# A change to a kernel

A Trainium2 kernel in Tile. Each change is traced through the code before it is run; then its result is given, and at the end why.

## The inputs

From the reference program:

~~~python
kernel_name = 'mk_adaln_attn_ffn_d1_seqx_r4_c9ca4f'
~~~

The reference program's inputs, by name, type and shape:

~~~text
x: float32 [4, 512, 512]
fside_BxSxS_0: float32 [4, 512, 512]
cond_512: float32 [4, 128]
L0_cond_w: float32 [512]
L0_cond_u: float32 [512]
L0_attn_ln1_g: float32 [512]
L0_attn_ln1_b: float32 [512]
L0_attn_ln2_g: float32 [512]
L0_attn_ln2_b: float32 [512]
L0_attn_tm_w: float32 [512]
L0_attn_tm_u: float32 [512]
L0_attn_tm_mu_r: float32 [512]
L0_attn_tm_mu_k: float32 [512]
L0_attn_tm_mu_v: float32 [512]
L0_attn_tm_Wr: float32 [512, 512]
L0_attn_tm_Wk: float32 [512, 512]
L0_attn_tm_Wv: float32 [512, 512]
L0_attn_tm_Wout: float32 [512, 512]
L0_attn_cm_mu_r: float32 [512]
L0_attn_cm_mu_k: float32 [512]
L0_attn_cm_Wr: float32 [512, 512]
L0_attn_cm_Wk: float32 [512, 512]
L0_attn_cm_Wv: float32 [512, 512]
L0_cond2_w: float32 [512]
L0_cond2_u: float32 [512]
L0_ffn_gate_w: float32 [32, 512]
L0_ffn_gate_bias: float32 [32]
L0_ffn_fc1_w: float32 [256, 512]
L0_ffn_fc2_w: float32 [512, 256]
L0_ffn_w1: float32 [32, 256, 256]
L0_ffn_w2: float32 [32, 256, 256]
L0_ffn_shared_up_w: float32 [1024, 512]
L0_ffn_shared_down_w: float32 [512, 1024]
~~~

## The kernel

This version passes the check below.

~~~python
import math
from contextlib import ExitStack
import concourse.bass as bass
import concourse.tile as tile
from concourse import mybir
from concourse._compat import with_exitstack
from concourse.masks import make_identity, make_upper_triangular
F32 = mybir.dt.float32
AF = mybir.ActivationFunctionType
ALU = mybir.AluOpType
AX = mybir.AxisListType
P = 128
B = 4
T = 512
C = 512
NC = C // P
E = 32
G = 4
EG = E // G
NT = T // P
BIG = 3.0e38
K = 8
NI = B * NT
ROWS = B * T
REGION = ROWS + P
PAIRS = 80
MIXED = 16
WIDTH = 256 + E + 1
SUMS = 4
EXP30 = math.exp(30.0)
UNIT = NC * T
VECS = [
    "L0_cond_w", "L0_cond_u", "L0_cond2_w", "L0_cond2_u",
    "L0_attn_ln1_g", "L0_attn_ln1_b", "L0_attn_ln2_g", "L0_attn_ln2_b", "L0_attn_tm_u",
    "L0_attn_tm_mu_r", "L0_attn_tm_mu_k", "L0_attn_tm_mu_v", "L0_attn_cm_mu_r", "L0_attn_cm_mu_k",
]
@with_exitstack
def model_kernel(ctx: ExitStack, tc: tile.TileContext, a: dict, out: bass.AP):
    nc = tc.nc
    const = ctx.enter_context(tc.tile_pool(name="const", bufs=1))
    keep = ctx.enter_context(tc.tile_pool(name="keep", bufs=1))
    dram = ctx.enter_context(tc.tile_pool(name="dram", bufs=1, space=bass.MemoryType.DRAM))
    big = keep.tile([P, 16 * UNIT], F32, tag="big", name="big")
    def views(first, n, count):
        o = first * UNIT
        return [big[:, o + i * n : o + (i + 1) * n] for i in range(count)]
    class Ring:
        def __init__(self, all_views):
            self.all, self.i = all_views, -1
        def __call__(self):
            self.i += 1
            return self.all[self.i % len(self.all)]
    def chunked(v, n=NC):
        return v.rearrange("p (c t) -> p c t", c=n)
    done = [None]
    def product(dst, lhs, rhs, n):
        for k in range(n):
            done[0] = nc.tensor.matmul(dst, lhsT=lhs(k), rhs=rhs(k), start=(k == 0), stop=(k == n - 1))
    ab = ctx.enter_context(ExitStack())
    psum = ab.enter_context(tc.tile_pool(name="psum", bufs=4, space=bass.MemoryType.PSUM))
    cpool = ab.enter_context(tc.tile_pool(name="cpool", bufs=1))
    bp = ab.enter_context(tc.tile_pool(name="bpool", bufs=1))
    def acc_tile():
        return psum.tile([P, 2, T], F32, tag="ps", name="ps")
    used = 0
    def ring(n, count, chunks=None):
        nonlocal used
        vs = [big[:, used + i * n : used + (i + 1) * n] for i in range(count)]
        used += n * count
        return Ring([chunked(v, chunks) for v in vs] if chunks else vs)
    y_ring = ring(UNIT, 3, NC)
    w_ring = ring(UNIT, 3, NC)
    m_ring = ring(UNIT, 3, NC)
    d_ring = ring(UNIT, 2, NC)
    g_ring = ring(UNIT, 1, NC)
    r_ring = ring(2 * T, 2, 2)
    h_ring = ring(UNIT, 1, NC)
    z_ring = ring(UNIT, 1, NC)
    z_ring.all.append(cpool.tile([P, NC, T], F32, tag="z", name="z"))
    step_rings = {"fnum": ring(T, 2), "euv": ring(T, 1)}
    assert used <= 16 * UNIT
    lat_ring = Ring([cpool.tile([P, NT, WIDTH], F32, tag=f"lat{i}", name="lat") for i in range(2)])
    side = cpool.tile([P, 10 * T], F32, tag="side", name="side")
    at = 0
    for tag, n, count in (("ekx", 2 * T, 2), ("k", T, 2), ("fden", T, 2), ("eu", T, 1), ("inv", T, 1)):
        step_rings[tag] = Ring([side[:, at + i * n : at + (i + 1) * n] for i in range(count)])
        at += n * count
    step_rings["k"].all += ring(T, 1).all
    assert used <= 16 * UNIT
    zero = z_ring.all[0].rearrange("p c t -> p (c t)")
    z_again = {0: y_ring.all[1], 1: y_ring.all[2], 2: y_ring.all[1]}
    sh_own = bp.tile([P, NC, T], F32, tag="sh", name="sh")
    shs = [[sh_own, chunked(views(13, UNIT, 1)[0])], [sh_own, chunked(side[:, :UNIT])]]
    halves_at = [views(9, 2 * T, 4), views(9, 2 * T, 1) + [side[:, UNIT + i * 2 * T : UNIT + (i + 1) * 2 * T] for i in range(3)]]
    bases = [[[chunked(v, 2) for v in vs[:2]], [chunked(v, 2) for v in vs[2:]]] for vs in halves_at]
    ET = mybir.EngineType
    written = ctx.enter_context(ExitStack())
    written.enter_context(tc.manual_schedule(engines={ET.PE, ET.SP, ET.DVE, ET.Activation}))
    first_k = step_rings["k"]()
    nc.sync.dma_start(first_k, a["side"][0, 0])
    vec = const.tile([P, len(VECS) * NC], F32, tag="vec", name="vec")
    nc.sync.dma_start(vec, a["vecs"])
    temb = const.tile([B, P], F32, tag="temb", name="temb")
    nc.sync.dma_start(temb, a["cond"])
    first_y = y_ring()
    for h in range(2):
        nc.sync.dma_start(
            first_y[:, 2 * h : 2 * h + 2, :], a["x"][0, 2 * h : 2 * h + 2].rearrange("c p t -> p c t")
        )
    ones = const.tile([P, P], F32, tag="ones", name="ones")
    nc.vector.memset(ones, 1.0)
    ident = const.tile([P, P], F32, tag="ident", name="ident")
    make_identity(nc, ident)
    def exps():
        nc.scalar.preload_act_table_set("natural_log_exp_and_others")
    exps()
    def col(name, c):
        i = VECS.index(name) * NC + c
        return vec[:, i : i + 1]
    def cols(name):
        i = VECS.index(name) * NC
        return vec[:, i : i + NC]
    ews = {}
    for cond in ("L0_cond", "L0_cond2"):
        ew = ews[cond] = const.tile([P, NC], F32, tag=cond + "ew", name="ew")
        nc.scalar.activation(ew, cols(cond + "_w"), AF.Exp)
        nc.scalar.activation(ew, ew, AF.Exp, scale=-1.0)
    tm_ub = const.tile([P, NC], F32, tag="tm_ub", name="tm_ub")
    nc.gpsimd.tensor_scalar(tm_ub, cols("L0_attn_tm_u"), math.log(1e8), None, ALU.add)
    own_g, prior_g, own_b = {}, {}, {}
    for which, mus in (("ln1", ("tm_mu_k", "tm_mu_v", "tm_mu_r")), ("ln2", ("cm_mu_k", "cm_mu_r"))):
        for mu in mus:
            own_g[mu] = const.tile([P, NC], F32, tag=mu + "g", name="own_g")
            prior_g[mu] = const.tile([P, NC], F32, tag=mu + "p", name="prior_g")
            own_b[mu] = const.tile([P, NC], F32, tag=mu + "b", name="own_b")
            m, g, b = (cols("L0_attn_" + n) for n in (mu, which + "_g", which + "_b"))
            nc.gpsimd.tensor_tensor(own_g[mu], m, g, ALU.mult)
            nc.gpsimd.tensor_tensor(own_b[mu], m, b, ALU.mult)
            nc.gpsimd.tensor_scalar(prior_g[mu], m, -1.0, 1.0, ALU.mult, ALU.add)
            nc.gpsimd.tensor_tensor(prior_g[mu], prior_g[mu], g, ALU.mult)
    def time_factor():
        tsum = const.tile([B, 1], F32, tag="tsum", name="tsum")
        nc.vector.tensor_reduce(tsum, temb, axis=AX.X, op=ALU.add)
        diagonal = const.tile([B, B], F32, tag="diagonal", name="diagonal")
        nc.vector.tensor_scalar(diagonal, ident[:B, :B], tsum, None, ALU.mult)
        ps = acc_tile()
        nc.tensor.matmul(ps[:, 0, :B], lhsT=ones[:B, :], rhs=diagonal, start=True, stop=True)
        tf = const.tile([P, B], F32, tag="tf", name="tf")
        nc.scalar.activation(tf, ps[:, 0, :B], AF.Sigmoid)
        tf_decay = const.tile([P, B], F32, tag="tf_decay", name="tf_decay")
        nc.vector.tensor_scalar(tf_decay, tf, 0.5, 0.5, ALU.mult, ALU.add)
        for cond, ew in ews.items():
            dec = decays[cond] = const.tile([P, B, NC], F32, tag=cond + "decay", name="decay")
            nc.vector.tensor_tensor(
                dec, ew.unsqueeze(1).to_broadcast([P, B, NC]), tf_decay.unsqueeze(2).to_broadcast([P, B, NC]), ALU.mult
            )
            rests[cond] = const.tile([P, B, NC], F32, tag=cond + "rest", name="rest")
            less = const.tile([P, B, NC], F32, tag=cond + "less", name="less")
            nc.vector.tensor_scalar(less, dec, -1.0, 1.0, ALU.mult, ALU.add)
            nc.vector.scalar_tensor_tensor(rests[cond], dec, 1.0, less, ALU.add, ALU.mult)
        nc.vector.tensor_scalar(tf_neg, tf, -0.2, -0.8, ALU.mult, ALU.add)
    decays, rests = {}, {}
    tf_neg = const.tile([P, B], F32, tag="tf_neg", name="tf_neg")
    eps = const.tile([P, 1], F32, tag="eps", name="eps")
    nc.vector.memset(eps, 1e-5)
    mean_w = const.tile([P, P], F32, tag="mean_w", name="mean_w")
    nc.vector.memset(mean_w, 1.0 / C)
    tiny = const.tile([P, 1], F32, tag="tiny", name="tiny")
    nc.vector.memset(tiny, 1e-30)
    before = const.tile([P, P], F32, tag="before", name="before")
    make_upper_triangular(nc, before, 1.0, diag=False)
    upto = const.tile([E, E], F32, tag="upto", name="upto")
    make_upper_triangular(nc, upto, 1.0, diag=True)
    lower = const.tile([P, G, G], F32, tag="lower", name="lower")
    nc.vector.memset(lower, 0.0)
    for g in range(1, G):
        nc.vector.memset(lower[:, g, 0:g], 1.0)
    def numbers(tag, p, n, step, base=0, pool=const):
        t = pool.tile([p, n], F32, tag=tag, name=tag)
        nc.gpsimd.iota(t, [[step, n]], base=base, channel_multiplier=0, allow_small_or_imprecise_dtypes=True)
        return t
    region = numbers("region", P, E, REGION, 1)
    token = const.tile([P, NI], F32, tag="token", name="token")
    nc.gpsimd.iota(token, [[P, NI]], base=0, channel_multiplier=1, allow_small_or_imprecise_dtypes=True)
    seen = const.tile([P, E], F32, tag="seen", name="seen")
    nc.vector.memset(seen, 0.0)
    x_dram = dram.tile([E * REGION + 3 * P, WIDTH], F32, tag="x_dram", name="x_dram")
    sum_dram = [dram.tile([ROWS + P, 256], F32, tag=f"sum{i}", name=f"sum{i}") for i in range(SUMS)]
    z_dram = [dram.tile([NC, P, T], F32, tag=f"z{b}", name=f"z{b}") for b in range(B)]
    base_dram = [dram.tile([NC, P, T], F32, tag=f"base{b}", name=f"base{b}") for b in range(B)]
    ekx_dram = [dram.tile([NC, P, 2, T], F32, tag=f"ekx{b}", name=f"ekx{b}") for b in range(B)]
    def wkv(b, cond, dst, first):
        summed = first and b == 0
        def tmp(tag):
            return step_rings[tag]()
        def load(c):
            if first and b == c == 0:
                return first_k
            k = tmp("k")
            nc.sync.dma_start(k, a["side"][b, c])
            if first:
                return k
            ekx = tmp("ekx").rearrange("p (i t) -> p i t", i=2)
            nc.sync.dma_start(ekx, ekx_dram[b][c])
            return k, ekx
        def chunk(c):
            if first:
                return ahead.pop(0), tmp("ekx").rearrange("p (i t) -> p i t", i=2)
            return ahead.pop(0)
        def exp_k(k, ekx):
            if first:
                nc.scalar.activation(ekx[:, 1, :], k, AF.Exp)
        def exp_u(c, k):
            eu = tmp("eu")
            nc.scalar.activation(eu, k, AF.Exp, bias=col(cond + "_u", c))
            return eu
        def finish():
            c, den, num, inv = behind.pop()
            nc.vector.tensor_tensor(den, den, inv, ALU.mult)
            nc.vector.scalar_tensor_tensor(num, inv, 1e8, num, ALU.min, ALU.mult)
            nc.vector.scalar_tensor_tensor(dst[:, c, :], den, -2.0, num, ALU.add, ALU.mult)
        depth = 2 if first else 1
        ahead, behind = [load(c) for c in range(depth)], []
        yield
        k, ekx = chunk(0)
        exp_k(k, ekx)
        eu = exp_u(0, k)
        if summed:
            time_factor()
        nc.scalar.activation(dst, dst, AF.Sigmoid)
        exps()
        yield
        for c in range(NC):
            decb = decays[cond][:, b, c : c + 1].to_broadcast([P, T])
            if c + depth < NC:
                ahead.append(load(c + depth))
            ek, ekv = ekx[:, 0, :], ekx[:, 1, :]
            if first:
                nc.vector.tensor_scalar(ek, ekv, EXP30, None, ALU.min)
                nc.vector.scalar_tensor_tensor(ekv, ekv, EXP30, k, ALU.min, ALU.mult)
                nc.sync.dma_start(ekx_dram[b][c], ekx)
            den, num = tmp("fden"), tmp("fnum")
            for f, data in ((den, ek), (num, ekv)):
                nc.vector.tensor_tensor_scan(f, decb, data, 0.0, ALU.mult, ALU.add)
                nc.scalar.activation(
                    f[:, : T - 1], f[:, : T - 1], AF.Identity, scale=rests[cond][:, b, c : c + 1]
                )
            euv = tmp("euv")
            nc.vector.scalar_tensor_tensor(euv, eu, EXP30, k, ALU.min, ALU.mult)
            if behind:
                finish()
            if c + 1 < NC:
                next_k, next_ekx = chunk(c + 1)
                exp_k(next_k, next_ekx)
            yield
            for f in (den, num):
                nc.vector.tensor_tensor_scan(f[:, ::-1], decb, f[:, ::-1], 0.0, ALU.mult, ALU.add)
            nc.vector.scalar_tensor_tensor(den, eu, EXP30, den, ALU.min, ALU.add)
            inv = tmp("inv")
            nc.scalar.activation(inv, den, AF.Ln, bias=tiny)
            nc.scalar.activation(inv, inv, AF.Exp, scale=-1.0)
            if summed:
                ps = acc_tile()[:, 0, :]
                nc.tensor.matmul(ps, lhsT=ident, rhs=euv, start=True, stop=False)
                nc.tensor.matmul(ps, lhsT=ident, rhs=num, start=False, stop=True)
            else:
                ps = num
                nc.vector.tensor_tensor(num, num, euv, ALU.add)
            nc.vector.scalar_tensor_tensor(num, ps, tf_neg[:, b : b + 1], dst[:, c, :], ALU.mult, ALU.mult)
            behind.append((c, den, num, inv))
            if c + 1 < NC:
                k, ekx = next_k, next_ekx
                eu = exp_u(c + 1, k)
            yield
        finish()
        yield
    ys, zs = {}, {}
    def first_wkv(b):
        y = ys[b] = y_ring() if b else first_y
        if b:
            nc.sync.dma_start(y, a["x"][b].rearrange("c p t -> p c t"))
        yield from wkv(b, "L0_cond", y, True)
    def second_wkv(b):
        z = zs[b] = z_ring()
        nc.gpsimd.dma_start(z, base_dram[b][:, :, :].rearrange("c p t -> p c t"))
        yield from wkv(b, "L0_cond2", z, False)
        if b + 1 < B:
            nc.gpsimd.dma_start(z_dram[b][:, :, :].rearrange("c p t -> p c t"), z)
        yield
    halves = [slice(0, NC // 2), slice(NC // 2, NC)]
    def over(v):
        return v.unsqueeze(1).to_broadcast([P, NC // 2, T])
    def layernorm(src, which, *mus, lone=False):
        sq = h_ring()
        def add_up(dst, v):
            nc.vector.tensor_tensor(dst, v[:, halves[0], :], v[:, halves[1], :], ALU.add)
            nc.vector.tensor_tensor(dst[:, 0, :], dst[:, 0, :], dst[:, 1, :], ALU.add)
        def mean(i, v, n):
            product(ps[:, i, :], lambda k: mean_w, lambda k: v[:, k, :], n)
        if not lone:
            add_up(sq[:, halves[0], :], src)
            yield
        ps = acc_tile()
        mean(0, *((src, NC) if lone else (sq, 1)))
        yield
        xc = d_ring()
        for s in halves:
            nc.vector.tensor_tensor(xc[:, s, :], src[:, s, :], over(ps[:, 0, :]), ALU.subtract)
            nc.scalar.activation(sq[:, s, :], xc[:, s, :], AF.Square)
        if not lone:
            yield
            add_up(sq[:, halves[0], :], sq)
        mean(1, sq, NC if lone else 1)
        yield
        rstd = cpool.tile([P, T], F32, tag="rstd", name="rstd")
        nc.scalar.activation(rstd, ps[:, 1, :], AF.Ln, bias=eps)
        nc.scalar.activation(rstd, rstd, AF.Exp, scale=-0.5)
        step = sq[:, 0, :]
        nc.vector.scalar_tensor_tensor(step, ps[:, 1, :], eps, rstd, ALU.add, ALU.mult)
        nc.vector.scalar_tensor_tensor(step, step, -0.5, rstd, ALU.mult, ALU.mult)
        nc.vector.scalar_tensor_tensor(rstd, step, 1.5, rstd, ALU.add, ALU.mult)
        for s in halves:
            nc.vector.tensor_tensor(xc[:, s, :], xc[:, s, :], over(rstd), ALU.mult)
        yield
        ms = []
        for mu in mus:
            m = m_ring()
            nc.scalar.copy(m[:, :, 0], own_b[mu])
            for c in range(NC):
                nc.scalar.activation(
                    m[:, c, 1:], xc[:, c, : T - 1], AF.Identity,
                    bias=col(f"L0_attn_{which}_b", c), scale=prior_g[mu][:, c : c + 1],
                )
                nc.vector.scalar_tensor_tensor(
                    m[:, c, :], xc[:, c, :], own_g[mu][:, c : c + 1], m[:, c, :], ALU.mult, ALU.add
                )
            ms.append(m)
            yield
        return ms
    tm = ["tm_Wk", "tm_Wv", "tm_Wr", "tm_Wout"]
    cm = ["cm_Wr", "cm_Wk", "cm_Wv"]
    both = tm[:3] + cm[:1] + tm[3:] + cm[1:]
    coming = iter(tm + both + both + both + cm)
    here = []
    def load_weights():
        name = next(coming, None)
        if name:
            here.append((name, w_ring()))
            nc.sync.dma_start(here[-1][1], a[name])
    def dense(name, m):
        while len(here) < 3:
            n = len(here)
            load_weights()
            if len(here) == n:
                break
        loaded, w = here.pop(0)
        assert loaded == name
        got = []
        for s in halves:
            ps = acc_tile()
            for k in range(NC):
                for i in range(2):
                    f = s.start + i
                    done[0] = nc.tensor.matmul(
                        ps[:, i, :], lhsT=w[:, k, f * P : (f + 1) * P], rhs=m[:, k, :],
                        start=(k == 0), stop=(k == NC - 1),
                    )
            got.append((s, ps))
            yield
        return got
    def time_mix(b):
        y = ys[b]
        mk, mv, mr = yield from layernorm(y, "ln1", "tm_mu_k", "tm_mu_v", "tm_mu_r", lone=b < 2)
        g = g_ring()
        for s, ps in (yield from dense("tm_Wk", mk)):
            for i in range(2):
                c = s.start + i
                nc.scalar.activation(g[:, c, :], ps[:, i, :], AF.Sigmoid, bias=tm_ub[:, c : c + 1])
        exps()
        yield
        for s, ps in (yield from dense("tm_Wv", mv)):
            nc.vector.tensor_tensor(g[:, s, :], g[:, s, :], ps, ALU.mult)
        yield
        for s, ps in (yield from dense("tm_Wr", mr)):
            r = r_ring()
            nc.scalar.activation(r, ps, AF.Sigmoid)
            nc.vector.tensor_tensor(g[:, s, :], g[:, s, :], r, ALU.mult)
        exps()
        yield
        for s, ps in (yield from dense("tm_Wout", g)):
            nc.vector.tensor_tensor(y[:, s, :], y[:, s, :], ps, ALU.add)
        yield
        add_to_base(b, y)
        yield
    def add_to_base(b, v):
        nc.gpsimd.dma_start(base_dram[b][:, :, :].rearrange("c p t -> p c t"), v, accum_op=ALU.add)
    def channel_mix(b):
        mr, mk = yield from layernorm(ys[b], "ln2", "cm_mu_r", "cm_mu_k")
        gate = d_ring()
        for s, ps in (yield from dense("cm_Wr", mr)):
            nc.scalar.activation(gate[:, s, :], ps, AF.Sigmoid)
        exps()
        yield
        k2 = g_ring()
        for s, ps in (yield from dense("cm_Wk", mk)):
            nc.scalar.activation(k2[:, s, :], ps, AF.Relu)
            nc.scalar.activation(k2[:, s, :], k2[:, s, :], AF.Square)
        yield
        for s, ps in (yield from dense("cm_Wv", k2)):
            nc.vector.tensor_tensor(gate[:, s, :], gate[:, s, :], ps, ALU.mult)
        yield
        add_to_base(b, gate)
        yield
    fg = bp.tile([P, NC, 256 + E], F32, tag="fg", name="fg")
    gate_b = const.tile([P, E], F32, tag="gate_b", name="gate_b")
    def load_router():
        nc.sync.dma_start(fg[:, :, :256], a["fc1"])
        nc.sync.dma_start(fg[:, :, 256:], a["gate_w"])
        nc.sync.dma_start(gate_b, a["gate_b"].to_broadcast([P, E]))
    def small(tag, shape, dtype=F32, bufs=1):
        return bp.tile([P, *shape], dtype, tag=tag, name=tag, bufs=bufs)
    def route(b):
        z = zs[b]
        score = small("score", [NT, E])
        lats = lat_ring()
        for t in range(0, NT, 2):
            ps = acc_tile()
            for i in range(2):
                o = (t + i) * P
                product(ps[:, i, : 256 + E], lambda k: z[:, k, o : o + P], lambda k: fg[:, k, :], NC)
            nc.scalar.activation(score[:, t : t + 2, :], ps[:, :, 256 : 256 + E], AF.Sigmoid)
            if t and b == 0:
                exps()
            nc.scalar.copy(lats[:, t : t + 2, :256], ps[:, :, :256])
        sb = small("sb", [NT * G, EG])
        nc.vector.tensor_tensor(
            sb.rearrange("p (t g) e -> p t (g e)", t=NT), score,
            gate_b.unsqueeze(1).to_broadcast([P, NT, E]), ALU.add,
        )
        top = small("top", [NT * G, EG])
        for i in range(NT * G):
            nc.vector.max(out=top[:, i, :], in_=sb[:, i, :])
        gs = small("gs", [NT, G])
        nc.vector.tensor_tensor(
            gs.rearrange("p t g -> p (t g)"), top[:, :, 0], top[:, :, 1], ALU.add
        )
        other = gs.unsqueeze(2).to_broadcast([P, NT, G, G])
        own = gs.unsqueeze(3).to_broadcast([P, NT, G, G])
        ahead = small("ahead", [NT, G, G])
        equal = small("equal", [NT, G, G])
        nc.vector.tensor_tensor(ahead, other, own, ALU.is_gt)
        nc.vector.tensor_tensor(equal, other, own, ALU.is_equal)
        nc.vector.tensor_tensor(
            equal, equal, lower.unsqueeze(1).to_broadcast([P, NT, G, G]), ALU.mult
        )
        nc.vector.tensor_tensor(ahead, ahead, equal, ALU.add)
        rank = small("rank", [NT * G])
        nc.vector.tensor_reduce(
            rank, ahead.rearrange("p t g j -> p (t g) j"), axis=AX.X, op=ALU.add
        )
        on = small("on", [NT * G])
        nc.vector.tensor_scalar(on, rank, 2.0, None, ALU.is_lt)
        off = small("off", [NT * G])
        nc.vector.tensor_scalar(off, on, -1.0, BIG, ALU.add, ALU.mult)
        nc.vector.tensor_tensor(sb, sb, on.unsqueeze(2).to_broadcast([P, NT * G, EG]), ALU.mult)
        nc.vector.tensor_tensor(sb, sb, off.unsqueeze(2).to_broadcast([P, NT * G, EG]), ALU.add)
        sbt = sb.rearrange("p (t g) e -> p t (g e)", t=NT)
        top8 = small("top8", [NT, 8])
        left = small("left", [NT, E])
        for t in range(NT):
            nc.vector.max(out=top8[:, t, :], in_=sbt[:, t, :])
            nc.vector.match_replace(
                out=left[:, t, :], in_to_replace=top8[:, t, :], in_values=sbt[:, t, :],
                imm_value=-1.1 * BIG,
            )
        mask = small("mask", [NT, E])
        nc.vector.tensor_tensor(mask, left, sbt, ALU.not_equal)
        prior = small("prior", [NT, E])
        for t in range(NT):
            last = seen if t == 0 else prior[:, t - 1, :]
            nc.vector.tensor_copy(prior[:, t, :], seen) if t == 0 else nc.vector.tensor_tensor(
                prior[:, t, :], last, mask[:, t - 1, :], ALU.add
            )
        nc.vector.tensor_tensor(seen, prior[:, NT - 1, :], mask[:, NT - 1, :], ALU.add)
        yield
        norm = small("norm", [NT])
        cw = small("cw", [NT, E])
        nc.vector.tensor_tensor(cw, mask, score, ALU.mult)
        nc.vector.tensor_reduce(norm, cw, axis=AX.X, op=ALU.add)
        nc.vector.reciprocal(norm, norm)
        nc.vector.scalar_tensor_tensor(
            lats[:, :, 256 : 256 + E], cw, 2.5, norm.unsqueeze(2).to_broadcast([P, NT, E]), ALU.mult, ALU.mult
        )
        ps = acc_tile()
        flat = ps[:, 0, : NT * E]
        nc.tensor.matmul(
            flat, lhsT=before, rhs=mask.rearrange("p t e -> p (t e)"), start=True, stop=False
        )
        nc.tensor.matmul(
            flat, lhsT=ones, rhs=prior.rearrange("p t e -> p (t e)"), start=False, stop=True
        )
        rows = small("rows", [NT, E])
        nc.vector.tensor_tensor(
            rows, flat.rearrange("p (t e) -> p t e", t=NT),
            region.unsqueeze(1).to_broadcast([P, NT, E]), ALU.add,
        )
        nc.vector.tensor_tensor(rows, rows, mask, ALU.mult)
        eight = small("eight", [NT, K])
        for t in range(NT):
            nc.vector.max(out=eight[:, t, :], in_=rows[:, t, :])
        index = small("index", [NT * K], mybir.dt.uint32, bufs=2)
        nc.vector.tensor_scalar(index, eight.rearrange("p t k -> p (t k)"), -1.0, None, ALU.add)
        yield
        for t in range(NT):
            i = b * NT + t
            s = nc.gpsimd.tensor_copy(lats[:, t, 256 + E : 257 + E], token[:, i : i + 1])
            tc.add_manual_dep(
                s.ins, done[0].ins.name,
                mybir.DependencyInfo(mybir.DependencyClass.Sync, mybir.DependencyReason.DATA),
                reason="a tile's scatters at a time",
            )
            for k in range(K):
                i = t * K + k
                s = nc.gpsimd.indirect_dma_start(
                    out=x_dram[:, :],
                    out_offset=bass.IndirectOffsetOnAxis(ap=index[:, i : i + 1], axis=0),
                    in_=lats[:, t, :],
                    in_offset=None,
                    bounds_check=E * REGION - 1,
                )
                tc.declare_no_dep(s.ins, group="scatter", reason="no two write one row")
                tc.add_to_no_dep_group("scatter", s.ins)
            yield
    pieces = iter([(n, q, i) for g in range(2) for q in range(2) for n in ("up", "down") for i in range(2)])
    sw_here = []
    def shared_ahead():
        while len(sw_here) < 3:
            piece = next(pieces, None)
            if piece is None:
                break
            n, q, i = piece
            w = bp.tile([P, NC, 2 * P], F32, tag="sw", name="sw", bufs=3)
            nc.sync.dma_start(w, a[n][q][:, :, i * 2 * P : (i + 1) * 2 * P])
            sw_here.append(w)
    def shared_weights():
        shared_ahead()
        return sw_here.pop(0)
    def shared(g):
        rows = (2 * g, 2 * g + 1)
        z = []
        for b in rows:
            if b + 1 < B:
                z.append(z_again[b])
                nc.sync.dma_start(z[-1], z_dram[b][:, :, :].rearrange("c p t -> p c t"))
            else:
                z.append(zs[b])
        shared_ahead()
        yield
        sh, base = shs[g], bases[g]
        stores = []
        def store():
            for i, j in stores:
                engine = nc.scalar if g and j else nc.sync
                engine.dma_start(base_dram[rows[i]][halves[j]].rearrange("c p t -> p c t"), base[i][j])
            stores.clear()
        for q in range(2):
            for s in halves:
                w = shared_weights()
                for i in range(2):
                    ps = acc_tile()
                    for f in range(2):
                        product(ps[:, f, :], lambda k: w[:, k, f * P : (f + 1) * P], lambda k: z[i][:, k, :], NC)
                    nc.scalar.activation(sh[i][:, s, :], ps, AF.Relu)
                    nc.scalar.activation(sh[i][:, s, :], sh[i][:, s, :], AF.Square)
                yield
            for j, s in enumerate(halves):
                w = shared_weights()
                if q == 0:
                    for i in range(2):
                        nc.sync.dma_start(base[i][j], base_dram[rows[i]][s].rearrange("c p t -> p c t"))
                for i in range(2):
                    ps = acc_tile()
                    for f in range(2):
                        product(ps[:, f, :], lambda k: w[:, k, f * P : (f + 1) * P], lambda k: sh[i][:, k, :], NC)
                    nc.vector.tensor_tensor(base[i][j], base[i][j], ps, ALU.add)
                store()
                if q == 1:
                    stores += [(0, j), (1, j)]
                yield
        store()
    def load_experts(unit):
        v = big[:, unit * UNIT : (unit + 1) * UNIT].rearrange("p (e w n) -> p e w n", e=2, w=2)
        for i, n in enumerate(("w1", "w2")):
            nc.sync.dma_start(v[:, :, i, :], a[n][2 * unit : 2 * unit + 2].rearrange("e p k c -> p e (k c)"))
    def clear_tails():
        zeros = bp.tile([P, WIDTH], F32, tag="zeros", name="zeros")
        nc.vector.memset(zeros, 0.0)
        nc.gpsimd.iota(
            zeros[:, 256 + E : 257 + E], [[0, 1]], base=ROWS, channel_multiplier=1,
            allow_small_or_imprecise_dtypes=True,
        )
        for i in range(3):
            if i < 2:
                spare = x_dram[E * REGION : E * REGION + 2 * P, :].rearrange("(p j) n -> j p n", j=2)[i]
            else:
                spare = x_dram[E * REGION + 2 * P :, :]
            s = nc.scalar.dma_start(spare, zeros)
            tc.declare_no_dep(s.ins, group="scatter", reason="no two write one row")
            tc.add_to_no_dep_group("scatter", s.ins)
        yield
        ps = acc_tile()
        nc.tensor.matmul(ps[:1, 0, :E], lhsT=ones[:, 0:1], rhs=seen, start=True, stop=True)
        tail = bp.tile([1, E], F32, tag="tail", name="tail")
        nc.vector.tensor_tensor(tail, ps[:1, 0, :E], region[:1, :], ALU.add)
        ends = bp.tile([1, E], mybir.dt.int32, tag="ends", name="ends")
        nc.vector.tensor_scalar(ends, tail, -1.0, None, ALU.add)
        yield
        for e in range(E):
            _, (row,) = nc.values_load_multi_w_load_instructions(
                ends[0:1, e : e + 1], engines=[mybir.EngineType.SP], min_val=0, max_val=E * REGION,
                skip_runtime_bounds_check_because="a region has room for every row and a slot's tail",
            )
            s = nc.sync.dma_start(x_dram[bass.ds(row, P), :], zeros)
            tc.declare_no_dep(s.ins, group="scatter", reason="no two write one row but with zeros")
            tc.add_to_no_dep_group("scatter", s.ins)
            if e % 4 == 3:
                yield
    def slot_table():
        single_no = numbers("single_no", E, 2 * MIXED, 1, pool=bp)
        pair_no = numbers("pair_no", E, PAIRS, 1, pool=bp)
        pair_row = numbers("pair_row", 1, PAIRS, 2 * P, pool=bp)
        full = numbers("full", E, ROWS // P, P, pool=bp)
        evens = numbers("evens", E, MIXED, 2, pool=bp)
        ps = acc_tile()
        nc.tensor.matmul(ps[:E, 0, 0:1], lhsT=seen, rhs=ones[:, 0:1], start=True, stop=True)
        count = bp.tile([E, 1], F32, tag="count", name="count")
        nc.vector.tensor_copy(count, ps[:E, 0, 0:1])
        filled = bp.tile([E, ROWS // P], F32, tag="filled", name="filled")
        nc.vector.tensor_scalar(filled, full, count, None, ALU.is_lt)
        kinds = bp.tile([E, 2], F32, tag="kinds", name="kinds")
        halves_of = filled.rearrange("e (n i) -> e i n", i=2)
        tiles = bp.tile([E, 2], F32, tag="tiles", name="tiles")
        nc.vector.tensor_reduce(tiles, halves_of, axis=AX.X, op=ALU.add)
        nc.vector.tensor_tensor(kinds[:, 0:1], tiles[:, 0:1], tiles[:, 1:2], ALU.subtract)
        nc.vector.tensor_copy(kinds[:, 1:2], tiles[:, 1:2])
        room = bp.tile([E, 1], F32, tag="room", name="room")
        nc.vector.tensor_scalar(room, kinds[:, 1:2], -2.0 * P, float(REGION), ALU.mult, ALU.add)
        behind = bp.tile([E, 1], F32, tag="behind", name="behind")
        nc.vector.tensor_scalar(behind, kinds[:, 1:2], 2.0 * P, None, ALU.mult)
        yield
        ps = acc_tile()
        nc.tensor.matmul(ps[:E, 0, 0:2], lhsT=upto, rhs=kinds, start=True, stop=True)
        nc.tensor.matmul(ps[:E, 1, 0:1], lhsT=ones[:E, :E], rhs=kinds[:, 0:1], start=True, stop=True)
        end = bp.tile([E, 3], F32, tag="end", name="end")
        nc.vector.tensor_copy(end[:, 0:2], ps[:E, 0, 0:2])
        nc.vector.tensor_copy(end[:, 2:3], ps[:E, 1, 0:1])
        mixed = bp.tile([E, MIXED], F32, tag="mixed", name="mixed")
        nc.vector.tensor_scalar(mixed, evens, end[:, 2:3], None, ALU.is_lt)
        first = bp.tile([E, 1], F32, tag="first", name="first")
        nc.vector.tensor_reduce(first, mixed, axis=AX.X, op=ALU.add)
        nc.vector.tensor_tensor(end[:, 1:2], end[:, 1:2], first, ALU.add)
        past = bp.tile([E, PAIRS], F32, tag="past", name="past")
        nc.vector.tensor_scalar(past, pair_no, end[:, 1:2], None, ALU.is_ge)
        past_1 = bp.tile([E, 2 * MIXED], F32, tag="past_1", name="past_1")
        nc.vector.tensor_scalar(past_1, single_no, end[:, 0:1], None, ALU.is_ge)
        begin = bp.tile([E, 1], F32, tag="begin", name="begin")
        nc.vector.tensor_tensor(begin, end[:, 0:1], kinds[:, 0:1], ALU.subtract)
        own_1 = bp.tile([E, 2 * MIXED], F32, tag="own_1", name="own_1")
        nc.vector.scalar_tensor_tensor(own_1, single_no, begin, past_1, ALU.is_ge, ALU.subtract)
        yield
        ps = acc_tile()
        nc.tensor.matmul(ps[:1, 0, :PAIRS], lhsT=ones[:E, 0:1], rhs=past, start=True, stop=True)
        nc.tensor.matmul(ps[:1, 0, P : P + PAIRS], lhsT=room, rhs=past, start=True, stop=True)
        nc.tensor.matmul(ps[:1, 1, : 2 * MIXED], lhsT=ones[:E, 0:1], rhs=past_1, start=True, stop=True)
        nc.tensor.matmul(ps[:1, 1, P : P + 2 * MIXED], lhsT=behind, rhs=own_1, start=True, stop=True)
        expert = bp.tile([1, PAIRS], F32, tag="expert", name="expert")
        nc.vector.tensor_scalar(expert, ps[:1, 0, :PAIRS], float(E - 1), None, ALU.min)
        row = bp.tile([1, PAIRS], F32, tag="row", name="row")
        nc.vector.tensor_scalar(first[:1, :], first[:1, :], -2.0 * P, None, ALU.mult)
        nc.vector.scalar_tensor_tensor(row, pair_row, first[:1, :], ps[:1, 0, P : P + PAIRS], ALU.add, ALU.add)
        nc.vector.tensor_scalar(row, row, float(E * REGION), None, ALU.min)
        expert_1 = bp.tile([1, MIXED, 2], F32, tag="expert_1", name="expert_1")
        row_1 = bp.tile([1, MIXED, 2], F32, tag="row_1", name="row_1")
        flat = lambda v: v.rearrange("o n i -> o (n i)")
        nc.vector.tensor_copy(flat(expert_1), ps[:1, 1, : 2 * MIXED])
        nc.vector.scalar_tensor_tensor(
            flat(row_1), flat(expert_1), float(REGION), ps[:1, 1, P : P + 2 * MIXED], ALU.mult, ALU.add
        )
        spare_1 = bp.tile([1, MIXED, 2], F32, tag="spare_1", name="spare_1")
        nc.vector.tensor_scalar(spare_1, expert_1, float(E), 2.0 * P, ALU.is_equal, ALU.mult)
        nc.vector.tensor_tensor(row_1, row_1, spare_1, ALU.add)
        nc.vector.tensor_scalar(flat(expert_1), flat(expert_1), float(E - 1), None, ALU.min)
        for i in range(2):
            for got, of_pair, off in ((expert_1, expert, 0.0), (row_1, row, float(i * P))):
                g, pair = got[:, :, i], of_pair[:, :MIXED]
                nc.vector.scalar_tensor_tensor(g, g, -off, pair, ALU.add, ALU.subtract)
                nc.vector.tensor_tensor(g, g, mixed[:1, :], ALU.mult)
                nc.vector.scalar_tensor_tensor(g, g, off, pair, ALU.add, ALU.add)
        for (w, c, x), e, r in ((where, expert, row), (where_1, flat(expert_1), flat(row_1))):
            nc.vector.tensor_scalar(w, e, float(UNIT // 2), None, ALU.mult)
            nc.vector.tensor_scalar(c, e, 256.0, None, ALU.add)
            nc.vector.tensor_copy(x, r)
    def tables(n, tag):
        return [const.tile([1, n], mybir.dt.int32, tag=tag + i, name=tag + i) for i in "wcx"]
    where, where_1 = tables(PAIRS, "where_"), tables(2 * MIXED, "single_")
    W1 = {b: first_wkv(b) for b in range(B)}
    W2 = {b: second_wkv(b) for b in range(B)}
    TM = {b: time_mix(b) for b in range(B)}
    CM = {b: channel_mix(b) for b in range(B)}
    R = {b: route(b) for b in range(B)}
    S = {g: shared(g) for g in range(2)}
    def run(*steps):
        for g in steps:
            next(g, None)
    def clear_sum(i, j):
        s = sum_dram[i]
        if j < 2:
            nc.sync.dma_start(s[j * ROWS // 2 : (j + 1) * ROWS // 2, :].rearrange("(p r) n -> p (r n)", p=P), zero)
        else:
            nc.sync.dma_start(s[ROWS:, :], zero[:, :256])
    sums = iter([(i, j) for j in range(3) for i in range(SUMS)])
    def begin_base(b):
        nc.sync.dma_start(base_dram[b][:, :, :], a["x"][b])
    w1, w2, t, c, r, sh = W1, W2, TM, CM, R, S
    nc.gpsimd.memset(zero, 0.0)
    run(*[w1[0]] * 7, w1[1], w1[0], w1[0], w1[0], w1[1], w1[0])
    for _ in range(3):
        load_weights()
    begin_base(0)
    run(t[0], w1[1], t[0], w1[1], t[0], t[0], t[0], t[0], t[0], t[0])
    run(w1[1], w1[1], t[0], t[0], t[0])
    run(w1[1], w1[1], t[0], t[0], t[0])
    run(w1[1], w1[2], w1[1], w1[1])
    begin_base(1)
    run(t[1], t[0], t[0], t[1], t[0], w1[2], w1[2], w1[2], t[1], t[1], t[0], t[1], t[1], t[0])
    c3 = c[B - 1]
    def together(t, c, then, *fill):
        left = list(fill)
        def f(n):
            for _ in range(n):
                run(*left.pop(0))
                part = next(sums, None)
                if part:
                    clear_sum(*part)
        run(c, t, t)
        f(1)
        run(t, c, t, t)
        f(1)
        run(c)
        f(1)
        run(c)
        f(1)
        run(t, t, t)
        f(1)
        run(*[c] * 5)
        f(1)
        run(t)
        f(1)
        run(t, t)
        f(1)
        run(c)
        if then is not c3:
            run(then)
            f(2)
            run(then, c, c, then, t)
            f(1)
            run(then, t, c, c, c)
            f(2)
            run(then, then, then, then, c, c)
        else:
            f(2)
            run(c, c, t, then, then, then, t)
            f(1)
            run(c, c, c, then)
            f(2)
            run(then, then, then, r[1], sh[0], c, c)
        assert not left
    a1, a2, a3 = w1[2], w1[3], w2[0]
    together(
        t[1], c[0], t[2],
        [a1], [a1], [a1], [a1], [a1], [a1, a2], [a1, a2], [a2], [a2], [a2], [a2], [a2], [a2],
    )
    begin_base(2)
    a1, a2 = w1[3], w2[0]
    together(
        t[2], c[1], t[3],
        [a1], [a1, a2], [a1], [a2, a2], [a2], [a2], [a2], [a2], [a2], [a2], [a2], [a2, a2], [],
    )
    begin_base(3)
    load_router()
    a1, a2 = w2[1], r[0]
    together(
        t[3], c[2], c[3],
        [a1], [a2], [a1, a1], [a1], [a1], [a1], [a1], [a1], [a1, a2], [a1], [a1, a1, sh[0]], [a2], [a2],
    )
    run(c[3], c[3], w2[2], c[3], c[3], c[3], r[0], w2[2], w2[2], c[3], w2[2], r[1], c[3], c[3], r[0], w2[2], w2[2])
    run(w2[2], w2[2], c[3], c[3])
    written.close()
    units = iter([3, 4, 5, 6, 7, 8, 11, 12, 0, 14, 15, 2, 13, 10, 1, 9])
    clear, table = clear_tails(), slot_table()
    with tc.manual_schedule(engines={ET.PE, ET.SP}):
        def piece(g, *steps):
            run(sh[g], *steps)
            load_experts(next(units))
        a1, a2 = w2[2], w2[3]
        run(clear)
        load_experts(next(units))
        piece(0, r[1], a1, a1, a1, a1)
        piece(0, r[1], a2)
        piece(0, r[1], r[2], a2, a2, a2)
        piece(0, r[1], r[2], a2, a2)
        piece(0, r[2], a2, a2)
        piece(0, r[2], a2, a2, a2)
        piece(0, r[2], a2, r[3], sh[1])
        run(sh[0])
        piece(1, r[2], r[3])
        piece(1, r[3], clear, table)
        piece(1, r[3], clear, clear, table)
        piece(1, r[3], clear, clear, table)
        piece(1, r[3], clear, clear)
        piece(1, clear, clear)
        piece(1)
        piece(1, sh[1])
    for g in (clear, table):
        assert next(g, "end") == "end"
    for g in (*W1.values(), *W2.values(), *TM.values(), *CM.values(), *R.values(), *S.values()):
        assert next(g, "end") == "end"
    ab.close()
    with (
        tc.tile_pool(name="epool", bufs=2, reuse_waits="tile") as ep,
    ):
        slot_psum = ExitStack()
        eps_ = slot_psum.enter_context(
            tc.tile_pool(name="epsum", bufs=2, space=bass.MemoryType.PSUM, reuse_waits="tile")
        )
        def table(t, at, n, engine, most):
            _, got = nc.values_load_multi_w_load_instructions(
                t[0:1, at : at + n], engines=[engine], min_val=0, max_val=most,
                skip_runtime_bounds_check_because="the table is clamped when it is made",
            )
            return got
        def of_pair(which, i, engine, most):
            if i < MIXED:
                return table(where_1[which], 2 * i, 2, engine, most)
            return table(where[which], i, 1, engine, most) * 2
        def fetch(i):
            xg = ep.tile([P, 2, WIDTH], F32, tag="xg", name="xg", bufs=6)
            rows = of_pair(2, i, ET.SP, E * REGION)
            if i < MIXED:
                for j, row in enumerate(rows):
                    nc.sync.dma_start(xg[:, j, :], x_dram[bass.ds(row, P), :])
            else:
                nc.sync.dma_start(xg, x_dram[bass.ds(rows[0], 2 * P), :].rearrange("(p j) n -> p j n", j=2))
            return xg
        def tile4(tag, shape, bufs=2):
            return ep.tile([P, *shape], F32, tag=tag, name=tag, bufs=bufs)
        def turn(src, tag):
            ps = eps_.tile([P, 2, 2, P], F32, tag=tag, name=tag)
            for j in range(2):
                for k in range(2):
                    nc.tensor.transpose(ps[:, k, j, :], src[:, j, k * P : (k + 1) * P], ident)
            return ps
        def weights(at, of, k):
            return big[:, bass.ds(at + (of * 2 + k) * 256, 256)]
        def rows_times(src, at, of, tag):
            ps = eps_.tile([P, 2, 256], F32, tag=tag, name=tag)
            for j in range(2):
                for k in range(2):
                    nc.tensor.matmul(
                        ps[:, j, :], lhsT=src[:, k, j, :], rhs=weights(at[j], of, k),
                        start=(k == 0), stop=(k == 1),
                    )
            return ps
        def inner(src, w):
            ps = eps_.tile([P, 2, 2, P], F32, tag="h_ps", name="h_ps")
            for m in range(2):
                for k in range(2):
                    nc.tensor.matmul(
                        ps[:, m, :, :], lhsT=w[:, k, m * P : (m + 1) * P], rhs=src[:, k, :, :],
                        start=(k == 0), stop=(k == 1),
                    )
            return ps
        def slots(i, xg):
            ps = turn(xg, "xt_ps")
            xt = tile4("xt", [2, 2, P])
            if i < MIXED:
                nc.vector.tensor_copy(xt, ps)
            else:
                nc.scalar.copy(xt, ps)
                w1 = tile4("w1", [2, 256])
                o = of_pair(0, i, ET.Activation, (E - 1) * (UNIT // 2))[0]
                nc.scalar.copy(w1.rearrange("p k n -> p (k n)"), big[:, bass.ds(o, 512)])
            yield
            at = of_pair(0, i, ET.PE, (E - 1) * (UNIT // 2))
            h = tile4("ht", [2, 2, P])
            if i < MIXED:
                ps = rows_times(xt, at, 0, "h_ps")
                r = tile4("hr", [2, 256])
                nc.scalar.activation(r, ps, AF.Relu)
                yield
                ps = turn(r, "ht_ps")
                nc.scalar.activation(h, ps, AF.Square)
            else:
                ps = inner(xt, w1)
                r = tile4("hr", [2, 256])
                nc.scalar.activation(r, ps.rearrange("p m j r -> p m (j r)"), AF.Relu)
                yield
                nc.vector.tensor_tensor(h.rearrange("p m j r -> p m (j r)"), r, r, ALU.mult)
            yield
            ps = rows_times(h, at, 1, "y_ps")
            y = tile4("yo", [2, 256], bufs=6)
            index = ep.tile([P, 2], mybir.dt.uint32, tag="index", name="index", bufs=9)
            nc.vector.tensor_copy(index, xg[:, :, 256 + E])
            for j, column in enumerate(of_pair(1, i, ET.DVE, 256 + E - 1)):
                nc.vector.tensor_scalar(y[:, j, :], ps[:, j, :], xg[:, j, bass.ds(column, 1)], None, ALU.mult)
                nc.gpsimd.indirect_dma_start(
                    out=sum_dram[(2 * i + j) % SUMS][:, :],
                    out_offset=bass.IndirectOffsetOnAxis(ap=index[:, j : j + 1], axis=0),
                    in_=y[:, j, :], in_offset=None,
                    bounds_check=ROWS + P - 1, compute_op=ALU.add,
                )
            yield
        live = []
        with tc.manual_schedule(engines={ET.DVE}):
            for i in range(PAIRS + 3):
                if i < PAIRS:
                    live.append(slots(i, fetch(i)))
                for s in live:
                    next(s, None)
                if len(live) > 3:
                    live.pop(0)
        slot_psum.close()
        fc2 = tile4("fc2", [2, C], bufs=1)
        nc.sync.dma_start(fc2, a["fc2"])
        base = []
        for b in range(B):
            base.append(tile4(f"base{b}", [NC, T], bufs=1) if b + 1 < B else chunked(views(13, UNIT, 1)[0]))
            if b + 1 < B:
                nc.sync.dma_start(base[b], base_dram[b][:, :, :].rearrange("c p t -> p c t"))
        got = Ring([v.rearrange("p (t n) -> p t n", t=NT) for v in views(1, NT * 256, 4 * SUMS)])
        lat_t = Ring([chunked(v, 2) for v in views(10, 2 * T, 2)])
        res_ring = Ring([chunked(v, 2) for v in views(11, 2 * T, 4)])
        with tc.tile_pool(name="fpsum", bufs=2, space=bass.MemoryType.PSUM, reuse_waits="tile") as fps:
            for b in range(B):
                parts = []
                for s in sum_dram:
                    g = got()
                    nc.sync.dma_start(g, s[b * T : (b + 1) * T, :].rearrange("(t p) n -> p t n", p=P))
                    parts.append(g)
                if b + 1 == B:
                    nc.sync.dma_start(base[b], base_dram[b][:, :, :].rearrange("c p t -> p c t"))
                while len(parts) > 1:
                    for i in range(len(parts) // 2):
                        nc.vector.tensor_tensor(parts[i], parts[i], parts.pop(), ALU.add)
                ps = fps.tile([P, 2, T], F32, tag="lt", name="lt")
                for t in range(NT):
                    for k in range(2):
                        nc.tensor.transpose(
                            ps[:, k, t * P : (t + 1) * P], parts[0][:, t, k * P : (k + 1) * P], ident
                        )
                yl = lat_t()
                nc.scalar.copy(yl, ps)
                for j in range(2):
                    ps = fps.tile([P, 2, T], F32, tag="ps", name="ps")
                    for i in range(2):
                        o = (2 * j + i) * P
                        product(ps[:, i, :], lambda k: fc2[:, k, o : o + P], lambda k: yl[:, k, :], 2)
                    res = res_ring()
                    nc.vector.tensor_tensor(res, base[b][:, 2 * j : 2 * j + 2, :], ps, ALU.add)
                    nc.sync.dma_start(out[b, 2 * j : 2 * j + 2].rearrange("c p t -> p c t"), res)
def kernel(**inputs):
    import numpy as np
    import concourse.bacc as bacc
    from concourse.bass_utils import run_bass_kernel_spmd
    inp = {k: np.asarray(v) for k, v in inputs.items()}
    def chunks(m):
        return m.reshape(-1, P, m.shape[-1]).transpose(1, 0, 2)
    arrays = {
        "x": inp["x"].transpose(0, 2, 1).reshape(B, NC, P, T),
        "side": inp["fside_BxSxS_0"].transpose(0, 2, 1).reshape(B, NC, P, T),
        "cond": inp["cond_512"],
        "vecs": np.concatenate([inp[n].reshape(NC, P).T for n in VECS], axis=1),
        "gate_w": chunks(inp["L0_ffn_gate_w"].T),
        "gate_b": inp["L0_ffn_gate_bias"].reshape(1, E),
        "up": np.stack([chunks(m.T) for m in np.split(inp["L0_ffn_shared_up_w"], 2, axis=0)]),
        "down": np.stack([chunks(m.T) for m in np.split(inp["L0_ffn_shared_down_w"], 2, axis=1)]),
        "fc1": chunks(inp["L0_ffn_fc1_w"].T),
        "fc2": chunks(inp["L0_ffn_fc2_w"].T),
        "w1": inp["L0_ffn_w1"].transpose(0, 2, 1).reshape(E, 2, P, 256).transpose(0, 2, 1, 3),
        "w2": inp["L0_ffn_w2"].transpose(0, 2, 1).reshape(E, 2, P, 256).transpose(0, 2, 1, 3),
    }
    for n in ("tm_Wr", "tm_Wk", "tm_Wv", "tm_Wout", "cm_Wr", "cm_Wk", "cm_Wv"):
        arrays[n] = chunks(inp["L0_attn_" + n].T)
    nc = bacc.Bacc("TRN2", target_bir_lowering=False, num_devices=1)
    feed, args = {}, {}
    for n, v in arrays.items():
        feed[f"in_{n}"] = np.ascontiguousarray(v)
        args[n] = nc.dram_tensor(f"in_{n}", v.shape, mybir.dt.from_np(v.dtype), kind="ExternalInput").ap()
    out = nc.dram_tensor("out_0", (B, NC, P, T), F32, kind="ExternalOutput").ap()
    with tile.TileContext(nc) as tc:
        model_kernel(tc, args, out)
    r = run_bass_kernel_spmd(nc, [feed], core_ids=[0])
    got = r.results[0]["out_0"]
    return np.ascontiguousarray(got.reshape(B, C, T).transpose(0, 2, 1))
~~~

## The check

Each version is built for the chip and then run in the instruction-level simulator with its race detector on. The run must end, and the outputs must be finite and agree with the reference within bounds. A version can fail by a data race, a semaphore race, a deadlock, NaN or inf, wrong values, a read of memory that it has not written, or a refusal by the build. The simulator fills memory that was never written with NaN and refuses most reads of bytes that still belong to an earlier tile. Tile gives a tile its slot at its first write; tiles of one tag take their slots in the order in which the code first writes them, while other ready work may be reordered; a deadlock over slots is found when the kernel is built.

## Change 1, to the kernel above

~~~diff
--- before.py
+++ after.py
@@ -791,7 +791,7 @@
     a1, a2 = w2[1], r[0]
     together(
         t[3], c[2], c[3],
-        [a1], [a2], [a1, a1], [a1], [a1], [a1], [a1], [a1], [a1, a2], [a1], [a1, a1, sh[0]], [a2], [a2],
+        [a1], [a1], [a1], [a1], [a2], [a1], [a1], [a1], [a1, a1], [a1, a2], [a1, sh[0]], [a1, a2], [a2],
     )
     run(c[3], c[3], w2[2], c[3], c[3], c[3], r[0], w2[2], w2[2], c[3], w2[2], r[1], c[3], c[3], r[0], w2[2], w2[2])
     run(w2[2], w2[2], c[3], c[3])
~~~

### Trace

1. The diff has one hunk, the fill list of the third `together(t[3], c[2], c[3], ...)`, with `a1 = w2[1]` and `a2 = r[0]`. It alters when steps of `second_wkv(1)`, `route(0)` and `shared(0)` are issued. Among the buffers touched by those steps: `z_ring`, the step rings, PSUM tag `ps`, `seen`, `z_dram[0]`, `z_dram[1]`, and `z_again` (views of `y_ring`). No shape, tag or pool changes.

2. Does the list still satisfy `assert not left`? With `then is c3`, `f` takes eight single fills, then 2, 1 and 2, which is 13. Both lists have 13 entries. `a1` appears 12 times in each (new: 4, then 3, then 2, 1, 1, 1), `a2` 4 times, `sh[0]` once. The totals match, so the final `assert next(g, "end") == "end"` lines are not disturbed.

3. What is in each step of `w2[1]`? Step 1 issues the loads and the z load from `base_dram[1]`. Step 2 does the sigmoid. Steps 3 to 10 are two per chunk for c = 0..3. Step 11 is the last `finish()` and its `yield`. Step 12 resumes after `yield from wkv(...)` and runs `nc.gpsimd.dma_start(z_dram[b]..., z)` as b + 1 = 2 < 4. The only writer of `z_dram[1]` is therefore step 12.

4. Is `route(0)` at fill 5 instead of fill 2 sound? Its z is `zs[0]`, finished by the 12 steps of `w2[0]` in the previous call (1 + 2 + 7 + 2). The `z_ring` slot is `all[0]`; `w2[1]` uses `all[1]`, and `w2[2]`, which returns to `all[0]`, starts only after this call. At fill 5, `t[3]` has run 8 steps in this call, after 8 in the previous one that ended its layernorm, and holds the two `ps` tiles of `tm_Wr`; `c[2]` has run 4, holding one `ps` tile. The route takes two in turn and drains them in the same step, out of 4. That closes, with no slot to spare.

5. The later route steps: step 2 moves from fill 9 to fill 10, both in the same `f(2)`, with one `acc_tile`. Steps 3 and 4 (fills 12 and 13) scatter tokens 0 and 1 of the tile list. `r[1]` first runs in the closing `run(then, then, then, r[1], sh[0], c, c)`, after `w2[1]` step 11 has completed `zs[1]` and after `r[0]` step 1 updated `seen`. Order is kept.

6. Is `sh[0]` step 1 still after the store of `z_dram[1]`? Its code loops `for b in rows` with rows (0, 1), and issues `nc.sync.dma_start(z[-1], z_dram[b][:, :, :]...)` for both. In the old list, the `a1` count through fill 11 is 1, 1, 3, 4, 5, 6, 7, 8, 9, 10, 12, and `sh[0]` stands after the second `a1` of fill 11; the store came first.

7. New list, running count of `a1`: fills 1 to 4 give 1, 2, 3, 4; fill 5 leaves 4; fills 6, 7, 8 give 5, 6, 7; fill 9 gives 9; fill 10 gives 10; fill 11 `[a1, sh[0]]` gives 11 and then runs `sh[0]`. Step 12 comes in fill 12, `[a1, a2]`. The load `z_again[1] = y_ring.all[2]` from `z_dram[1]` is thus issued before the sole store to it.

8. Can Tile restore the order? Dependencies are derived from accesses in the order the code issues them. At that point `z_dram[1]` has no writer, so no read-after-write edge exists; the later store can only be placed behind the read as write-after-read. SP is also under `manual_schedule`, so its load keeps its written place. `z_dram[0]` is unaffected, as its store was in the previous call.

9. What does the load get? `z_dram[1]` is a DRAM tile with no earlier writer, so all NC × P × T of its elements are unwritten, filled with NaN. `shared(0)` would use them as `z[1]` in its up products for batch row 1, and then in `base_dram[1]`. The first event is the read itself of memory never written, on every schedule.

10. Weighing: steps 4 and 5 close, step 7 does not. The certain fault is the load of `z_dram[1]` ahead of its store. It is expected to be reported as a read of unwritten memory; should such a DMA read be let through, NaN in the output of row 1 would follow.

Verdict before the run: it reads memory that it has not written, or goes out of bounds (chance of passing: 3 in 100).

### Result

The version produced NaN or inf.

~~~text
NonfiniteError: z1_172 has 262144 nan elements, 100%
~~~

## Trying a fix

Step 7 found this fault. `z1_172` is likely `z_dram[1]`, and 262144 is its 4 × 128 × 512 elements, hence 100% NaN. The repair returns the twelfth `a1`, which issues the store, from fill 12 to fill 11, ahead of `sh[0]`.

~~~diff
--- before.py
+++ after.py
@@ -792,5 +792,5 @@
     together(
         t[3], c[2], c[3],
-        [a1], [a1], [a1], [a1], [a2], [a1], [a1], [a1], [a1, a1], [a1, a2], [a1, sh[0]], [a1, a2], [a2],
+        [a1], [a1], [a1], [a1], [a2], [a1], [a1], [a1], [a1, a1], [a1, a2], [a1, a1, sh[0]], [a2], [a2],
     )
     run(c[3], c[3], w2[2], c[3], c[3], c[3], r[0], w2[2], w2[2], c[3], w2[2], r[1], c[3], c[3], r[0], w2[2], w2[2])
~~~

The twelfth `a1` now stores `z_dram[1]` before `sh[0]` loads it, so the load gets a read-after-write dependency. The list keeps 13 fills, with 12, 4 and 1 steps. Fills 11 to 13 equal those of the passing kernel. The moved `route(0)` step takes its two `ps` tiles in turn beside the one that `c[2]` holds and the two that `t[3]` holds, up to four of four. A queue-order conflict is the remaining small risk. Chance of passing: 94 in 100.

The patched version passed the check.

The run confirms, in the simulator only, that storing `z_dram[1]` ahead of `sh[0]` cures the fault. The moved `a2` steps at fills 5 and 10 stay. What is given up is the split of the last two `a1` steps over fills 11 and 12. By the code, moving `sh[0]` into fill 12 after its `a1` would also put the store first; that place was not run.

## Why change 1 failed

Dependencies are tracked in the order in which the code issues the accesses, so a load traced before the only store of its tile gets no edge that makes it wait for that store. Before the change, twelve `a1` steps stood ahead of `sh[0]`, and that count alone protected the load.

A chip would be harmed too: by the code, the load takes whatever those HBM bytes held, and `shared(0)` multiplies it as row 1's input; the bytes need not be NaN.

The trace in hindsight. Step 7 decided it, and step 8 closed the way out. One forecast missed: step 10 and the verdict expected a report of a read of unwritten memory, but the run was reported as NaN or inf, on `z1_172`, which carries the name that `name=f"z{b}"` gives to `z_dram[1]`, and not on the output of row 1. The fault that step 10 names is the right one. The message bears out step 9, since all elements of that tile are NaN. The patched version keeps the moved route steps at fills 5 and 10, which supports the closings in steps 4 and 5 as far as the simulator goes. Step 5 has one slip that does not bear on the result: the route steps in fills 12 and 13 scatter token tiles 0 and 1, of 128 tokens each, and not tokens 0 and 1.

To carry over. When a change moves generator steps in a hand-written interleaving, count the steps up to each consumer and check that each write whose data a consumer needs is issued before the consumer's read, including a store that comes after the generator's last compute step.
